# A change to a kernel

A Trainium2 kernel in raw Bass. Each change is traced through the code before it is run; then its result is given, and at the end why.

## The inputs

From the reference program:

~~~python
kernel_name = 'mk_conv_attn_hybrid_d4_conv_nchw128_r4_25f6aa'
~~~

The reference program's inputs, by name, type and shape:

~~~text
x: float32 [16, 32, 16, 16]
L0_conv_w_theta: float32 [4, 32]
L0_conv_w_phi: float32 [4, 32]
L0_conv_w_g: float32 [16, 32]
L0_conv_w_o: float32 [32, 16]
L0_conv_gamma: float32 [1]
L1_conv_gamma: float32 [32]
L1_conv_beta: float32 [32]
L1_conv_W_in: float32 [128, 32]
L1_conv_conv_w: float32 [64, 1, 4]
L1_conv_conv_b: float32 [64]
L1_conv_W_x: float32 [34, 64]
L1_conv_W_dt: float32 [64, 2]
L1_conv_b_dt: float32 [64]
L1_conv_A_log: float32 [64, 16]
L1_conv_D_skip: float32 [64]
L1_conv_W_out: float32 [32, 64]
L1_conv_W_p: float32 [32, 32]
L1_conv_b_p: float32 [32]
L1_conv_s1: float32 [1]
L1_conv_s2: float32 [1]
L2_attn_Wq: float32 [256, 32]
L2_attn_Wk: float32 [256, 32]
L2_attn_Wv: float32 [256, 32]
L2_attn_Wu: float32 [32, 256]
L2_attn_bu: float32 [32]
L2_ffn_router_w: float32 [32, 8]
L2_ffn_router_b: float32 [8]
L2_ffn_expert_w: float32 [8, 32, 32]
L2_ffn_expert_b: float32 [8, 32]
L3_attn_edge_index: int32 [2, 1048576]
L3_attn_edge_values: float32 [1048576]
L3_attn_positions: float32 [65536, 3]
L3_attn_qkv_w: float32 [32, 96]
L3_attn_qkv_b: float32 [96]
L3_attn_proj_w: float32 [32, 32]
L3_attn_proj_b: float32 [32]
L3_attn_gate_w: float32 [4, 1]
L3_attn_gate_b: float32 [4]
L3_ffn_ffn_w1: float32 [33, 19, 32, 128]
L3_ffn_ffn_b1: float32 [33, 19, 128]
L3_ffn_ffn_w2: float32 [33, 19, 128, 32]
L3_ffn_ffn_b2: float32 [33, 19, 32]
L3_ffn_wq: float32 [33, 19, 32, 32]
L3_ffn_wk: float32 [33, 19, 32, 32]
L3_ffn_wv: float32 [33, 19, 32, 32]
L3_ffn_wo: float32 [33, 19, 32, 32]
L3_ffn_attn_mask: bool [33, 19]
L3_ffn_ffn_mask: bool [33, 19]
~~~

## The kernel

This version passes the check below. Parts that the changes do not touch are left out, as marked.

~~~python
from contextlib import ExitStack
from itertools import islice
import concourse.bass as bass
from concourse import mybir
ALU = mybir.AluOpType
ACT = mybir.ActivationFunctionType
F32 = mybir.dt.float32
BF16 = mybir.dt.bfloat16
I32 = mybir.dt.int32
U32 = mybir.dt.uint32
U8 = mybir.dt.uint8
AX_X = mybir.AxisListType.X
AX_XY = mybir.AxisListType.XY
P = 128
C = 32
G = P // C
J = 4
N = 256
NT = J * N
# ... lines 20 to 23 left out
def hybrid_kernel(nc, a, out):
    with ExitStack() as ctx:
        def sb(name, shape, dt=F32):
            return ctx.enter_context(nc.sbuf_tensor(name, shape, dt))
        def sem(name):
            return ctx.enter_context(nc.semaphore(name))
        ps = ctx.enter_context(nc.psum_tensor("ps", [P, 8, HALF], F32))
        def bank(k, n=1):
            return ps[:, k:k + n, :].rearrange("p a b -> p (a b)")
# ... lines 33 to 41 left out
        X = sb("X", [P, NT])
# ... lines 43 to 121 left out
        WT = N // C
# ... lines 123 to 128 left out
        w_vu = sb("w_vu", [P, H2 * C])
        b_u = sb("b_u", [P, 1])
        band = sb("band", [P, 3, C])
        older, upto, after = band[:, 0, :], band[:, 1, :], band[:, 2, :]
# ... lines 133 to 135 left out
        s2_buf = [area(8 + k, 1) for k in range(3)]
        pt_buf = [area(11 + k, 1) for k in range(2)]
        lu_buf = [area(13 + 2 * k, 2).rearrange("p (g m w q) -> p g m w q", g=G, m=WT, w=2) for k in range(2)]
        vm_buf = [area(19 + k, 1) for k in range(4)]
        PAD = C + N
        xpad = work[:, 17 * NT:17 * NT + J * PAD].rearrange("p (j t) -> p j t", t=PAD)
        UNITS = 2 * J
        SEGS = G * WT
        mx2 = sb("mx2", [P, 2, SEGS])
        sm2 = sb("sm2", [P, 2, SEGS])
# ... lines 146 to 171 left out
        CHUNK = 16
# ... lines 173 to 177 left out
        e_row = [area(9 + 4 * k, 2).bitcast(I32) for k in range(3)] + [flat2(dA).bitcast(I32)]
        e_col = [area(11 + 4 * k, 2).bitcast(I32) for k in range(3)] + [flat2(dBu).bitcast(I32)]
# ... lines 180 to 182 left out
        k_a = hC[:, 1, SEG:2 * SEG].bitcast(I32)
        k_b = hC[:, 1, 2 * SEG:3 * SEG].bitcast(I32)
        k_key = hC[:, 1, 3 * SEG:4 * SEG].bitcast(I32)
        seg_bits = b_sb[:, 1, 0:SEG].bitcast(I32)
        top48 = b_sb[:, 1, SEG:SEG + SLOTS]
        d_a = b_sb[:, 1, 320:320 + SLOTS].bitcast(I32)
        d_b = b_sb[:, 1, 384:384 + SLOTS].bitcast(I32)
        d_c = b_sb[:, 1, 448:448 + SLOTS].bitcast(I32)
        d_row = b_sb[:, 1, 512:512 + SLOTS].bitcast(I32)
        d_col = b_sb[:, 1, 576:576 + SLOTS].bitcast(I32)
# ... lines 193 to 197 left out
        weight = sb("weight", [P, 1], I32)
        p_base = sb("p_base", [P, 2], I32)
# ... lines 200 to 208 left out
        g_row = dBu[:, 0, 0:GW].bitcast(I32)
        g_col = dBu[:, 1, 0:GW].bitcast(I32)
        g_x = hC[:, 0, SLOTS * C // 2:SLOTS * C // 2 + GW].bitcast(I32)
        g_u = hC[:, 0, SLOTS * C // 2 + GW:SLOTS * C // 2 + 2 * GW]
        over = sb("over", [P, 2])
        over_i = sb("over_i", [1, 1], I32)
# ... lines 215 to 252 left out
        STEPS = NB * NOPS
# ... lines 254 to 288 left out
        ctrl = sb("ctrl", [1, 1], I32)
# ... lines 290 to 343 left out
        a3_node = sem("a3_node")
        a3_sb = sem("a3_sb")
        at3_sb = sem("at3_sb")
        o3_ps = sem("o3_ps")
        o3_sb = sem("o3_sb")
        p3_ps = sem("p3_ps")
        dma_w2 = sem("dma_w2")
        dma_ex = sem("dma_ex")
# ... lines 352 to 363 stand in the diff
        s2_scale = sem("s2_scale")
        s2_prob = sem("s2_prob")
# ... lines 366 to 371 stand in the diff
        gate_sb = sem("gate_sb")
        gate_ps = sem("gate_ps")
        split_sb = sem("split_sb")
        gate_copied = sem("gate_copied")
        spread_ps = sem("spread_ps")
        gated_sb = sem("gated_sb")
        ex_ps = sem("ex_ps")
        y2_ps = sem("y2_ps")
# ... lines 380 to 442 left out
        def load_w0(names):
            for g in range(G):
                r = slice(C * g, C * g + C)
# ... lines 446 to 448 left out
        def load_wo():
            for g in range(G):
                r = slice(C * g, C * g + C)
# ... lines 452 to 454 left out
        def load_w1():
# ... lines 456 to 460 left out
            for g in range(G):
                r = slice(C * g, C * g + C)
# ... lines 463 to 472 left out
            for v in range(2):
                r = slice(64 * v, 64 * v + 64)
# ... lines 475 to 477 left out
        def load_w2():
# ... lines 479 to 482 left out
            for g in range(G):
                r = slice(C * g, C * g + C)
# ... lines 485 to 492 left out
        def load_w3():
# ... lines 494 to 496 left out
            for g in range(G):
                r = slice(C * g, C * g + C)
# ... lines 499 to 504 left out
                for h in range(H3):
                    c = slice(2 * C + hd * h, 2 * C + hd * h + hd)
                    yield w_v3[r, h, hd * h:hd * h + hd], qkv[:, c]
                h, c = g, slice(2 * C + hd * g, 2 * C + hd * g + hd)
# ... lines 509 to 518 left out
        def step_weight(dst, name, at, copies=G):
            src = a["L3_ffn_" + name].rearrange("b o x y -> (b o) x y")[bass.ds(at, 1), :, :] \
                .rearrange("o x y -> (o x) y")
            return dst, src if copies == 1 else broadcast_rows(src, copies)
        def load_attention_step(at):
            for k, name in enumerate(("wq", "wk", "wv", "wo")):
                yield step_weight(w4[:, k, :], name, at)
        def step_vector(name, at, copies):
            src = a["L3_ffn_" + name].rearrange("b o x -> (b o) x")[bass.ds(at, 1), :].rearrange("o x -> x o")
# ... lines 528 to 551 left out
            def link(ins):
                count[0] += 1
                ins.then_inc(chain, 1)
                eng.wait_ge(chain, count[0])
            return link
        def weigh_planes(eng, k, q):
            r = slice(CHUNK * q, CHUNK * (q + 1))
            return eng.tensor_tensor(plane_hot[k],
                                     col_hot[:, r, :].unsqueeze(2).to_broadcast([P, CHUNK, PLANES, C]),
                                     weighed[:, r, :].unsqueeze(3).to_broadcast([P, CHUNK, PLANES, C]),
                                     ALU.mult)
        def half(h):
            return slice(h * HALF, (h + 1) * HALF)
# ... lines 565 to 569 left out
        def _(sp):
# ... lines 571 to 626 left out
            with ExitStack() as nest:
                i = every_step(nest, sp, active)
                code, attends, feeds = step_flags(sp, active)
                at = (STEPS - (code >> 2)).with_bounds(min_val=0, max_val=STEPS - 1)
                with nc.allow_non_contiguous_dma("small biases"):
                    with sp.If(attends > 0):
                        for dst, src in load_attention_step(at):
# ... lines 634 to 636 left out
                    with sp.If(feeds > 0):
                        dst, src = step_weight(w1_4, "ffn_w1", at)
                        sp.dma_start(dst, src).then_inc(dma_f, 16)
                        hold(sp, ffn_act, FFN_ACT * i + 1)
                        sp.dma_start(b1_4, step_vector("ffn_b1", at, 1)).then_inc(dma_b1, 16)
                        dst, src = step_weight(w2_4, "ffn_w2", at, 1)
                        sp.dma_start(dst, src).then_inc(dma_g, 16)
                        sp.dma_start(b2_4, step_vector("ffn_b2", at, G)).then_inc(dma_g, 16)
# ... lines 645 to 655 left out
        def _(pool):
# ... lines 657 to 674 left out
            link(nc.gpsimd.iota(ops_at[:, :].bitcast(I32), pattern=[[1, NOPS]], base=0, channel_multiplier=0))
# ... lines 676 to 685 left out
            for g in range(G):
                r = slice(C * g, C * g + C)
# ... lines 688 to 710 left out
            for h in range(G):
                r = slice(C * h, C * h + C)
# ... lines 713 to 726 left out
            nc.gpsimd.tensor_copy(pick_state[:, :, :, :],
                                  diag[0:BC, :].rearrange("p (v n) -> p n v", v=2).unsqueeze(3)
                                  .to_broadcast([BC, S, 2, 64])).then_inc(w_rows_sb, 1)
            edge_keys(2)
            pool.wait_ge(w1_dve, 1)
            for v, w in ((0, w_in1), (1, w_in2)):
                last = nc.gpsimd.tensor_tensor(w_taps[:, v, :, :],
                                               w[:, 0:64].unsqueeze(1).to_broadcast([P, TAPS, 64]),
# ... lines 735 to 740 left out
            for h in range(G):
                r = slice(C * h, C * h + C)
                link(nc.gpsimd.affine_select(out=older[r, :], in_=older[r, :], compare_op=ALU.is_gt,
                                             fill=0.0, base=0, pattern=[[1, C]], channel_multiplier=-1))
                link(nc.gpsimd.affine_select(out=upto[r, :], in_=upto[r, :], compare_op=ALU.is_ge,
                                             fill=0.0, base=0, pattern=[[1, C]], channel_multiplier=-1))
                link(nc.gpsimd.affine_select(out=after[r, :], in_=after[r, :], compare_op=ALU.is_gt,
# ... lines 748 to 753 left out
            for g in range(G):
                r = slice(C * g, C * g + C)
# ... lines 756 to 765 left out
            def gather(i, done=gathered):
                nc.gpsimd.indirect_dma_start(
                    out=hit[:, i // C, 0, i % C:i % C + 1], out_offset=None,
                    in_=a["L3_attn_edge_values"].rearrange("(e o) -> e o", o=1),
                    in_offset=bass.IndirectOffsetOnAxis(ap=tab_i[:, i:i + 1], axis=0)).then_inc(done, 16)
# ... lines 771 to 781 left out
            def later_delta(j, quarter):
                r = slice(j * NT + quarter * N, j * NT + (quarter + 1) * N)
# ... lines 784 to 789 left out
            for i in range(J * S):
# ... lines 791 to 795 left out
                if i in GATHER_STEPS:
                    gather(GATHER_STEPS.index(i))
# ... lines 798 to 800 left out
            nc.gpsimd.memset(xpad[:, :, 0:C], 0.0).then_inc(filled, 1)
            def spaced_gather(i):
                pool.wait_ge(gathered, 16 * i)
                gather(i)
# ... lines 805 to 818 left out
            with pool.If(more > 0):
# ... lines 820 to 828 left out
                for i in range(2 * C):
                    gather(i, gathered_again)
                pool.wait_ge(gathered_again, 16 * 2 * C)
            pairs = lambda s: s.rearrange("p (s k) -> p s k", k=C)
            def window_weights(u):
                pool.wait_ge(s2_scale, u + 1)
                nc.gpsimd.tensor_tensor(pairs(s2_buf[u % 3]), pairs(s2_buf[u % 3]),
                                        sm2[:, u % 2, :].unsqueeze(2).to_broadcast([P, SEGS, C]),
                                        ALU.mult).then_inc(s2_prob, 1)
            def window_bands(u):
                src = pt_buf[u % 2].rearrange("p (g m q) -> p g m q", g=G, m=WT)
                dst = lu_buf[u % 2]
# ... lines 841 to 859 stand in the diff
            pool.wait_ge(hit_sb, 1)
            for k in range(2):
                nc.gpsimd.dma_start(bias_dram[k, :].rearrange("(s p c) -> p s c", s=2, c=C),
                                    hit[:, :, k, :]).then_inc(bias_out, 16)
            pool.wait_ge(bias_out, 32)
            for h in range(H3):
                for k, dst in ((0, wgt), (1, msk)):
                    nc.gpsimd.dma_start(dst[C * h:C * h + C, :, 0:C],
# ... lines 868 to 872 left out
            def block_weights(j):
# ... lines 874 to 876 left out
                nc.gpsimd.tensor_tensor(a_, keys[:, :, 0:C], mx3[:, j, :].unsqueeze(2)
                                        .to_broadcast([P, G * BL, C]), ALU.add).then_inc(a3_node, 1)
                pool.wait_ge(a3_node, j + 1)
                nc.gpsimd.tensor_tensor(a_, a_, sm3[:, j, :].unsqueeze(2).to_broadcast([P, G * BL, C]),
# ... lines 881 to 884 left out
        def _(act):
            def edge_floats(c):
                act.wait_ge(dma_e[c], 32)
                last = nc.scalar.activation(e_key[c], e_row[c], ACT.Copy, scale=-65536.0)
                if c > 0:
                    last = nc.scalar.activation(e_col[c].bitcast(F32), e_col[c], ACT.Copy)
# ... lines 891 to 896 left out
            nc.scalar.activation(theta, bank(0, 2), ACT.Copy).then_inc(first_sb, 1)
            act.wait_ge(filled, FILLED["bd"])
            for k, dst, groups in ((0, phi_bd, 2), (1, gp_bd, G)):
                act.wait_ge(pooled, POOLED["g" if k else "phi"])
                for g in range(groups):
                    r = slice(C * g, C * g + C)
                    last = nc.scalar.activation(dst[r, :, g, :], small[r, k, :, :], ACT.Copy)
# ... lines 904 to 906 left out
            nc.scalar.activation(vb, bank(0, 2), ACT.Copy).then_inc(first_sb, 1)
# ... lines 908 to 910 left out
            for h in range(2):
                act.wait_ge(first_ps, FIRST_PS["turned"] + h)
                nc.scalar.activation(pixels(att_t, h), bank(2 * h, 2), ACT.Copy).then_inc(first_sb, 1)
            edge_floats(2)
            n_act = [0]
            def link(ins):
                n_act[0] += 1
                ins.then_inc(act_chain, 1)
                act.wait_ge(act_chain, n_act[0])
# ... lines 920 to 963 left out
            def delta_parts(j):
                r = slice(j * NT, (j + 1) * NT)
# ... lines 966 to 971 left out
            def delta_log(j):
                r = slice(j * NT, (j + 1) * NT)
# ... lines 974 to 976 left out
            def round_part(r):
                act.wait_ge(part_ps, r + 1)
                nc.scalar.activation(c_part[r], bank(6, 2), ACT.Copy).then_inc(part_round, 1)
# ... lines 980 to 983 left out
            nc.scalar.activation(b_rows, bank(4, 2), ACT.Copy).then_inc(b_rows_sb, 1)
# ... lines 985 to 1007 left out
            for k in range(2):
                last = nc.scalar.activation(planes[:, 2 * k:2 * k + 2, :], plane_pair(k), ACT.Copy)
# ... lines 1010 to 1012 left out
            for k in range(2):
                last = nc.scalar.activation(turned[:, 2 * k:2 * k + 2, :], plane_pair(k), ACT.Copy)
# ... lines 1015 to 1020 left out
            for g in range(G):
                r = slice(C * g, C * g + C)
                nc.scalar.activation(w_km[r, :, r], bank(6)[r, 0:H2 * C].rearrange("p (h c) -> p h c", c=C),
                                     ACT.Copy, scale=float(C) ** -0.5)
            nc.scalar.activation(w_vu[:, :], bank(7)[:, 0:H2 * C], ACT.Copy).then_inc(w2_sb, 1)
            norm_steps(3, eps5)
            def first_queries(h):
                act.wait_ge(qm_ps, h + 1)
                nc.scalar.activation(qm[:, 0:2 * WT, h, :], bank(4 + h).rearrange("p (t q) -> p t q", q=C),
                                     ACT.Copy).then_inc(qm_sb, 1)
            def query_pair(k):
                h, i = QM_PAIRS[k]
                act.wait_ge(qm_ps, 4 + k + 1)
# ... lines 1034 to 1056 stand in the diff
            act.wait_ge(lg_shifted, 1)
            nc.scalar.activation(gate[:, :, :], gate[:, :, :], ACT.Exp).then_inc(lg_exp, 1)
            for h in range(2):
                act.wait_ge(gate_ps, h + 1)
                nc.scalar.activation(gate_parts[:, half(h)], bank(h)[0:THIRD, :], ACT.Copy,
                                     scale=-1.0).then_inc(gate_copied, 1)
            nc.scalar.activation(gate_t, bank(0, 2)[THIRD:P, :], ACT.Copy).then_inc(gate_copied, 1)
            norm_steps(5, eps5)
            act.wait_ge(dma_w3, n_w3)
            link(nc.scalar.activation(b_qh[:, :], head_scale[:, :], ACT.Copy, scale=b_q3[:, :]))
# ... lines 1067 to 1080 left out
            def block_out(j):
                act.wait_ge(o3_ps, j + 1)
                nc.scalar.activation(o3[:, j * N:(j + 1) * N], bank(4 + j % 2)[:, 0:N],
                                     ACT.Copy).then_inc(o3_sb, 1)
# ... lines 1085 to 1096 left out
            with ExitStack() as nest:
                i = every_step(nest, act, active)
                code, attends, feeds = step_flags(act, active)
                with act.If(attends > 0):
                    hold(act, attn_pe, ATTN_PE * i + 1)
                    nc.scalar.activation(q4, bank(0, 2), ACT.Copy).then_inc(attn_act, 1)
                    hold(act, attn_pe, ATTN_PE * i + 2)
                    nc.scalar.activation(v4.rearrange("p (g t) -> p g t", g=G), ps[:, 4:8, 0:N],
                                         ACT.Copy).then_inc(attn_act, 1)
# ... lines 1106 to 1114 left out
                    nc.scalar.activation(y4, bank(2, 2), ACT.Copy).then_inc(attn_act, 1)
# ... lines 1116 to 1132 left out
        def _(dve):
# ... lines 1134 to 1137 left out
            def edges(first, end):
                for piece in range(first, end):
                    c, part = piece // (EC // EH), piece % (EC // EH)
                    dve.wait_ge(key_sb, c + 1)
                    for q in range(PICKS):
                        n = slice(8 * (piece * PICKS + q), 8 * (piece * PICKS + q + 1))
                        last = V.max(cand[:, n], e_key[c][:, part * EH + q * SEG:part * EH + (q + 1) * SEG])
                    link(last)
                    for q in range(PICKS):
                        n = slice(8 * (piece * PICKS + q), 8 * (piece * PICKS + q + 1))
# ... lines 1148 to 1163 left out
            for g in (2, 3):
                r = slice(C * g, C * g + C)
# ... lines 1166 to 1172 left out
            seg = lambda t: t.rearrange("p (s m) -> p s m", m=64)
            per_seg = lambda t, h: t[:, 16 * h:16 * h + 16]
            wide = lambda t, h: per_seg(t, h).unsqueeze(2).to_broadcast([P, 16, 64])
            for h in range(2):
                dve.wait_ge(first_ps, FIRST_PS["logits"] + h)
                link(V.tensor_reduce(per_seg(mx0, h), seg(bank(4 + 2 * h, 2)), AX_X, ALU.max))
                V.tensor_tensor(seg(pixels(att, h)), seg(bank(4 + 2 * h, 2)), wide(mx0, h),
                                ALU.subtract).then_inc(shifted0, 1)
            for h in range(2):
                dve.wait_ge(first_sb, FIRST_SB["exp"] + h)
                link(V.tensor_reduce(per_seg(sm0, h), seg(pixels(att, h)), AX_X, ALU.add))
                link(V.reciprocal(per_seg(rs0, h), per_seg(sm0, h)))
                V.tensor_tensor(seg(pixels(att, h)), seg(pixels(att, h)), wide(rs0, h), ALU.mult).then_inc(prob0, 1)
# ... lines 1186 to 1210 left out
            link(V.tensor_reduce(wout_m[:, :], wout_t[:, :], AX_X, ALU.add))
# ... lines 1212 to 1234 left out
            link(V.tensor_tensor(k_b, k_b, cand_i.bitcast(I32), ALU.bitwise_or))
# ... lines 1236 to 1241 left out
            def slot_fields(slots, base, link):
                n = slice(0, slots)
                t = top48[:, n].bitcast(I32)
                link(V.tensor_scalar(d_a[:, n], t, 13, CELLS - 1, ALU.logical_shift_right, ALU.bitwise_and))
                link(V.tensor_scalar(d_b[:, n], t, 8191, None, ALU.bitwise_and))
                link(V.tensor_tensor(d_b[:, n], d_b[:, n], base.to_broadcast([P, slots]), ALU.bitwise_or))
# ... lines 1248 to 1260 left out
                return V.tensor_tensor(col_hot[:, n, :],
                                       rows_at[:, 0:C].unsqueeze(1).to_broadcast([P, slots, C]),
                                       d_col[:, n].unsqueeze(2).to_broadcast([P, slots, C]), ALU.is_equal)
            def hot_rows(k, q):
                for s_ in range(CHUNK):
                    at = CHUNK * q + s_
                    last = V.tensor_scalar(row_hot[k][:, s_, :], rows_at[:, :], d_at[:, at:at + 1], None,
# ... lines 1268 to 1273 left out
            def planes_to_table(dst, base, link, source, room):
                weights = source[:, :, 0:2 * C]
                shares = source[:, :, 2 * C:2 * C * PLANES].rearrange("p g (k c) -> p g k c", c=2 * C)
                inv_i = room[:, 0:G * 2 * C].rearrange("p (g c) -> p g c", g=G).bitcast(I32)
                symbols = room[:, G * 2 * C:G * 2 * C * PLANES].rearrange("p (g k c) -> p g k c", g=G, c=2 * C)
                k3_ = PLANES - 1
                link(V.tensor_scalar(inv_i, weights.bitcast(I32), 23, None, ALU.logical_shift_right))
                link(V.tensor_scalar(inv_i, inv_i, -1, 254, ALU.mult, ALU.add))
                link(V.tensor_scalar(inv_i, inv_i, 23, None, ALU.logical_shift_left))
                link(V.tensor_tensor(symbols, shares, inv_i.bitcast(F32).unsqueeze(2)
                                     .to_broadcast([P, G, k3_, 2 * C]), ALU.mult))
# ... lines 1285 to 1290 left out
                link(V.tensor_tensor(number, number, base.unsqueeze(2).to_broadcast([P, G, 2 * C]), ALU.add))
                link(V.scalar_tensor_tensor(number, weights, 0.0, number, ALU.is_gt, ALU.mult))
                return V.tensor_reduce(dst, number.rearrange("p g c -> p c g"), AX_X, ALU.max)
            sort_slots(k_key.bitcast(F32), SLOTS // 8, link)
            link(V.tensor_reduce(over[:, 0:1], cand.rearrange("p (s e) -> p s e", e=8)[:, :, 7:8]
                                 .rearrange("p s e -> p (s e)"), AX_X, ALU.max))
            link(V.tensor_scalar(over[:, 0:1], over[:, 0:1], FAR, None, ALU.add))
            link(V.tensor_reduce(over[:, 1:2], k_key.bitcast(F32), AX_X, ALU.max))
# ... lines 1299 to 1332 left out
            def gate_group(j):
                r = slice(j * NT, (j + 1) * NT)
# ... lines 1335 to 1405 left out
                    dve.sem_inc(gen_done, 1)
                    assert inside[0] == GEN, inside[0]
                table_indices(flink).then_inc(tab_dve, 1)
            def norm(k):
                for h in range(2):
                    norm_half(k, h, xn).then_inc(normed, 1)
            dve.wait_ge(filled, FILLED["alone"])
            for h in range(2):
# ... lines 1414 to 1430 stand in the diff
                link(V.tensor_reduce(sm2[:, u % 2, :], s2_buf[u % 3].rearrange("p (s k) -> p s k", k=C),
                                     AX_X, ALU.add))
                V.reciprocal(sm2[:, u % 2, :], sm2[:, u % 2, :]).then_inc(s2_scale, 1)
            def window_probs(u):
                dve.wait_ge(s2_prob, u + 1)
# ... lines 1436 to 1460 stand in the diff
                                       ALU.add).then_inc(x_new, 1)
            flat3 = lambda t: t[:, :, :].rearrange("p b k -> p (b k)")
            def bias_and_gates():
                dve.wait_ge(bias_in, 16 * 2 * H3)
                dg = diag[:, :].unsqueeze(1).to_broadcast([P, BL, C])
                link(V.memset(wgt[:, :, C:KN], 1.0))
                link(V.memset(msk[:, :, C:KN], 1.0))
                link(V.tensor_tensor(gate3[:, :, :], wgt[:, :, 0:C], dg, ALU.mult))
# ... lines 1469 to 1482 left out
            wide8 = lambda t: t[:, :].unsqueeze(2).to_broadcast([P, TT * G, E2])
            ranks = rank[:, :].unsqueeze(1).to_broadcast([P, TT * G, E2])
# ... lines 1485 to 1487 left out
            link(V.tensor_tensor(lg[:, :, :].rearrange("p (t g) e -> p t (g e)", g=G),
                                 lps.rearrange("p (t g) e -> p t (g e)", g=G),
                                 rb_all[:, :, :].rearrange("p g e -> p (g e)").unsqueeze(1)
                                 .to_broadcast([P, TT, G * E2]), ALU.add))
            def pick(sel, values, top):
                link(V.tensor_reduce(top[:, :], values, AX_X, ALU.max))
                link(V.tensor_tensor(sel[:, :, :], values, wide8(top), ALU.is_equal))
                link(V.tensor_tensor(sel[:, :, :], sel[:, :, :], ranks, ALU.mult))
                link(V.tensor_reduce(top2[:, :], sel[:, :, :], AX_X, ALU.max))
# ... lines 1497 to 1504 left out
            link(V.tensor_reduce(top1[:, :], gate[:, :, :], AX_X, ALU.add))
# ... lines 1506 to 1524 left out
            def block_keys(jp):
                s = slice(2 * BL * jp, 2 * BL * (jp + 1))
                dve.wait_ge(qkv3_ps, jp + 1)
                src = bank(6 + jp).rearrange("p (s k) -> p s k", k=C)
                link(V.tensor_reduce(mean3[:, s], src, AX_X, ALU.add))
# ... lines 1530 to 1535 left out
            def block_scores(j):
                keys = s3[j].rearrange("p (s k) -> p s k", k=KN)
                dve.wait_ge(s3_ps, j + 1)
                V.tensor_tensor(s3[j].rearrange("p (g x) -> p g x", g=G), ps[:, 0:4, 0:BL * KN],
                                added.unsqueeze(1).to_broadcast([P, G, BL * KN]), ALU.add).then_inc(s3_read, 1)
                dve.wait_ge(s3_read, j + 1)
                link(V.tensor_reduce(mx3[:, j, :], keys, AX_X, ALU.max))
                V.tensor_tensor(keys, keys, mx3[:, j, :].unsqueeze(2).to_broadcast([P, G * BL, KN]),
                                ALU.subtract).then_inc(s3_shift, 1)
            def block_sums(j):
                keys = s3[j].rearrange("p (s k) -> p s k", k=KN)
                dve.wait_ge(s3_exp, j + 1)
                link(V.tensor_reduce(sm3[:, j, :], keys, AX_X, ALU.add))
# ... lines 1549 to 1557 left out
            def last_weights():
# ... lines 1559 to 1562 left out
                link(V.tensor_tensor(a_, keys[:, :, 0:C], mx3[:, j, :].unsqueeze(2)
                                     .to_broadcast([P, G * BL, C]), ALU.add))
                link(V.tensor_tensor(a_, a_, sm3[:, j, :].unsqueeze(2).to_broadcast([P, G * BL, C]), ALU.mult))
            top_codes = area(12, 1)[0:1, 896:896 + NOPS]
            def step_codes():
# ... lines 1568 to 1574 left out
                link(V.tensor_reduce(top_codes, codes.rearrange("p b o -> p o b"), AX_X, ALU.max))
            def find_step(link):
                link(V.max(best8[:, :], h_t[0:1, 0:NOPS]))
                link(V.max_index(best8_i[:, :], best8[:, :], h_t[0:1, 0:NOPS]))
                link(V.tensor_tensor(one_hot[:, :], ops_at[:, :], best8_i[:, 0:1].to_broadcast([1, NOPS]),
# ... lines 1580 to 1583 left out
            def drop_blocks(link):
                link(V.tensor_scalar(later[:, :], code_top[:, :], code8[:, 0:1], None, ALU.is_lt))
                link(V.tensor_tensor(codes_left, codes, later[:, :].unsqueeze(2).to_broadcast([1, NB, NOPS]),
                                     ALU.mult))
                link(V.tensor_reduce(top_codes, codes_left.rearrange("p b o -> p o b"), AX_X, ALU.max))
# ... lines 1589 to 1628 left out
            with ExitStack() as nest:
# ... lines 1630 to 1632 left out
                with dve.If(attends > 0):
# ... lines 1634 to 1637 left out
                    for b in range(B):
                        hold(dve, attn_pe, ATTN_PE * i + 3 + 3 * b)
                        alink(V.tensor_reduce(mx4, bank(0).rearrange("p (h k) -> p h k", h=2), AX_X,
# ... lines 1641 to 1644 left out
                        V.tensor_tensor(p4.rearrange("p (h k) -> p h k", h=2),
                                        p4.rearrange("p (h k) -> p h k", h=2),
                                        mx4.unsqueeze(2).to_broadcast([P, 2, N]),
# ... lines 1648 to 1687 left out
        def _(pe):
# ... lines 1689 to 1727 left out
            for j in range(J):
                if j % 2 == 0:
                    pe.wait_ge(prob0, j // 2 + 1)
                for h in range(2):
                    for q in range(2):
                        at = (2 * j + h) * N + q * P
# ... lines 1734 to 1763 left out
            def input_taps(q):
                part, jp = q // 2, q % 2
                for k in range(TAPS if part == 0 else 1):
                    for v, src, w in ((0, x1, w_in1), (1, x2, w_in2)):
                        for g in range(G):
                            r = slice(C * g, C * g + C)
                            first = k if part == 0 else TAPS - 1
                            last = T.matmul(bank(4 * (1 - jp) + g)[64 * v:64 * v + 64, :],
                                            w_taps[r, v, k, :] if part == 0 else w[r, 64:128],
                                            src[r, 2 * jp:2 * jp + 2, first:first + N], start=(k == 0),
                                            stop=(part == 1 or k == TAPS - 1), skip_group_check=True)
# ... lines 1775 to 1784 left out
            def clear_planes():
                for g in range(G):
                    r = slice(C * g, C * g + C)
                    last = T.matmul(bank(PLANE_BANK[g])[:, 0:2 * P], zero_bf[r, :],
                                    zero_bf[r, :].unsqueeze(1).to_broadcast([C, 2, P]), start=True,
                                    stop=False, skip_group_check=True)
                return last
            def put_chunk(k, ends):
                for s_ in range(CHUNK):
                    for g in range(G):
                        r = slice(C * g, C * g + C)
                        last = T.matmul(bank(PLANE_BANK[g])[:, 0:N], plane_hot[k][r, s_, :, :].rearrange("p k c -> p (k c)"),
                                        row_hot[k][r, s_, :], start=False, stop=(ends and s_ == CHUNK - 1),
                                        skip_group_check=True)
# ... lines 1799 to 1811 left out
            def state_rows(k, at):
                for h in range(2):
                    for j in range(J):
                        last = T.matmul(bank(at + h)[2 * S * j:2 * S * (j + 1), :],
                                        w_rows[:, k, :, :].rearrange("p v n -> p (v n)"),
                                        u_act[:, j * NT + h * HALF:j * NT + (h + 1) * HALF], start=True,
                                        stop=(k == 0), skip_group_check=True)
                return last
            def part_left(r):
                pe.wait_ge(part_round, r)
                for h in range(2):
                    last = T.matmul(bank(6 + h), minus[:, :], c_part[r - 1][:, half(h)], start=False,
                                    stop=r == PARTS - 1, skip_group_check=True)
# ... lines 1825 to 1835 left out
            T.matmul(bank(7)[0:1, HALF - 1:HALF], over[:, 0:1], one_col[:, :], start=True, stop=True,
                     skip_group_check=True)
# ... lines 1838 to 1875 left out
            for h in range(2):
                for w, src in ((skip_1, x1), (skip_2, x2)):
                    T.matmul(bank(h), w, src[:, 2 * h:2 * h + 2, TAPS - 1:], start=(src is x1), stop=False,
                             skip_group_check=True)
            add_state(J * S - 1)
            pe.wait_ge(gated, J)
            for b in range(B):
                j, g = b // G, b % G
                last = T.matmul(bank(j // 2)[C * g:C * g + C, N * (j % 2):N * (j % 2) + N], wout_t[:, :],
                                z_act[:, b * N:(b + 1) * N], start=False, stop=True, skip_group_check=True)
# ... lines 1886 to 1890 left out
            for h in range(H2):
                for g in range(G):
                    r = slice(C * g, C * g + C)
# ... lines 1894 to 1925 left out
            def project(k, h, i):
                return T.matmul(bank(k), w_km[:, h, :], xpad[:, 2 * i:2 * i + 2, C:], start=True, stop=True)
# ... lines 1928 to 1935 left out
            def clear_outputs():
                pe.wait_ge(qm_sb, QM_READY)
                for k in range(2):
                    T.matmul(bank(6 + k), zero_bf[:, :], idle_bf[:, :], start=True, stop=False,
                             skip_group_check=True)
            def unit(u):
                return u // J, u % J
            def unit_scores(u):
# ... lines 1944 to 1950 stand in the diff
                        last = T.matmul(bank(g)[:, 2 * C * m:2 * C * m + 2 * C],
# ... lines 1952 to 1971 stand in the diff
                        q0 = j % 2 * N + m * C
                        last = T.matmul(bank(6 + j // 2)[C * g:C * g + C, q0:q0 + w * C],
                                        vm_buf[u % 4][:, g * N + m * C:g * N + m * C + C],
                                        lu_buf[u % 2][:, g, m, 0:w, :].rearrange("p w q -> p (w q)"), start=False,
# ... lines 1976 to 1996 stand in the diff
            pe.wait_ge(normed, 2 * 3)
            for t in range(TT):
                last = T.matmul(bank(4)[:, t * G * E2:(t + 1) * G * E2], xn[:, t * P:t * P + P],
                                r_bd[:, :, :].rearrange("p g e -> p (g e)"), start=True, stop=True)
            last.then_inc(lg_ps, 1)
            pe.wait_ge(gate_sb, 1)
            for q in range(TT):
                T.matmul(bank(q // 4)[THIRD:P, P * (q % 4):P * (q % 4) + P],
                         gate[:, G * q:G * q + G, :].rearrange("p g e -> p (g e)"), ident[:, :], start=True,
                         stop=True, skip_group_check=True)
            pe.wait_ge(split_sb, 1)
            for q in range(TT):
                last = T.matmul(bank(q // 4)[0:THIRD, P * (q % 4):P * (q % 4) + P],
                                split[:, q, :, :].rearrange("p k e -> p (k e)"), minus[:, :], start=True,
                                stop=True, skip_group_check=True)
# ... lines 2012 to 2048 left out
            def block_scores(j):
                for b in range(BL):
                    for g in range(G):
                        r = slice(C * g, C * g + C)
# ... lines 2053 to 2056 left out
            def block_output(j):
# ... lines 2058 to 2060 left out
                T.matmul(bank(4 + j % 2)[:, 0:N], zero_bf[:, :], idle_bf[:, 0:N], start=True, stop=False,
                         skip_group_check=True)
                for turned_weights in (gate_tr, at3[j % 2]):
                    if turned_weights is not gate_tr:
                        pe.wait_ge(at3_sb, j + 1)
                    for b in range(BL):
                        for g in range(G):
                            v0 = (2 * g + j % 2) * N + b * C
                            k0 = b * C if turned_weights is gate_tr else (g * BL + b) * C
                            last = T.matmul(bank(4 + j % 2)[C * g:C * g + C, b * C:b * C + C],
                                            vm3[j // 2][:, v0:v0 + C], turned_weights[:, k0:k0 + C],
                                            start=False,
                                            stop=(turned_weights is not gate_tr), skip_group_check=True)
# ... lines 2074 to 2107 left out
            def per_batch(k, weight, src):
                for g in range(G):
                    r = slice(C * g, C * g + C)
# ... lines 2111 to 2117 left out
            with ExitStack() as nest:
                i = every_step(nest, pe, active)
                code, attends, feeds = step_flags(pe, active)
                with pe.If(attends > 0):
# ... lines 2122 to 2126 left out
                    for g in range(G):
                        r = slice(C * g, C * g + C)
# ... lines 2129 to 2134 left out
                    for b in range(B):
                        g, j = b // J, b % J
                        r = slice(C * g, C * g + C)
# ... lines 2138 to 2160 left out
                with pe.If(feeds > 0):
# ... lines 2162 to 2166 left out
                    for g in range(G):
                        r = slice(C * g, C * g + C)
# ... lines 2169 to 2219 left out
~~~

## The check

Each version is built for the chip and then run in the instruction-level simulator with its race detector on. The run must end, and the outputs must be finite and agree with the reference within bounds. A version can fail by a data race, a semaphore race, a deadlock, NaN or inf, wrong values, a read of memory that it has not written, or a refusal by the build. The simulator fills memory that was never written with NaN and refuses most reads of bytes that still belong to an earlier tile.

## Change 1, to the kernel above

~~~diff
--- before.py
+++ after.py
@@ -352,12 +352,11 @@
         wu_ready = sem("wu_ready")
         w2_ps = sem("w2_ps")
         w2_sb = sem("w2_sb")
-        s2_copied = sem("s2_copied")
         qm_ps = sem("qm_ps")
         qm_sb = sem("qm_sb")
         s2_ps = sem("s2_ps")
         v2_ps = sem("v2_ps")
-        s2_read = sem("s2_read")
+        s2_merged = sem("s2_merged")
         v2_sb = sem("v2_sb")
         s2_shifted = sem("s2_shifted")
         s2_exp = sem("s2_exp")
@@ -366,6 +365,7 @@
         p2_t = sem("p2_t")
         p2_sb = sem("p2_sb")
         o2_ps = sem("o2_ps")
+        last_bands = sem("last_bands")
         lg_ps = sem("lg_ps")
         lg_shifted = sem("lg_shifted")
         lg_exp = sem("lg_exp")
@@ -841,19 +841,25 @@
                 pool.wait_ge(p2_t, u + 1)
                 if u >= 2:
                     pool.wait_ge(o2_ps, u - 1)
-                nc.gpsimd.tensor_tensor(dst[:, :, :, 0, :], src,
-                                        upto.unsqueeze(1).unsqueeze(1).to_broadcast([P, G, WT, C]), ALU.mult)
+                own = nc.gpsimd.tensor_tensor(dst[:, :, :, 0, :], src,
+                                              upto.unsqueeze(1).unsqueeze(1).to_broadcast([P, G, WT, C]), ALU.mult)
+                if u == UNITS - 2:
+                    own.then_inc(p2_sb, 1)
+                    return
                 nc.gpsimd.tensor_tensor(dst[:, :, 0:WT - 1, 1, :], src[:, :, 1:, :],
                                         after.unsqueeze(1).unsqueeze(1).to_broadcast([P, G, WT - 1, C]),
                                         ALU.mult).then_inc(p2_sb, 1)
             units_gathers = iter(range(EARLY, 2 * C))
-            for u in range(UNITS):
+            for u in range(UNITS - 1):
                 window_weights(u)
                 if u >= 1:
                     window_bands(u - 1)
-                for i in islice(units_gathers, 2 if u % 3 == 1 else 1):
-                    gather(i)
-            window_bands(UNITS - 1)
+                if u < UNITS - 2:
+                    for i in islice(units_gathers, 2 if u % 3 == 1 else 1):
+                        gather(i)
+            window_bands(UNITS - 2)
+            for i in units_gathers:
+                gather(i)
             pool.wait_ge(gathered, 16 * 2 * C)
             nc.gpsimd.tensor_tensor(hit[:, :, 0, :], hit[:, :, 0, :], hit[:, :, 1, :],
                                     ALU.mult).then_inc(hit_sb, 1)
@@ -1034,23 +1040,13 @@
                 nc.scalar.activation(qm[:, 2 * WT * i:2 * WT * (i + 1), h:h + 2, :].rearrange("p t h q -> p h t q"),
                                      bank(6, 2).rearrange("p (h t q) -> p h t q", h=2, q=C),
                                      ACT.Copy).then_inc(qm_sb, 1)
-            def window_keys(u):
-                act.wait_ge(s2_ps, u + 1)
-                if u >= 3:
-                    act.wait_ge(p2_t, u - 2)
-                nc.scalar.activation(s2_buf[u % 3].rearrange("p (s k) -> p s k", k=C),
-                                     bank(0, 4).rearrange("p (s w k) -> p s w k", w=2, k=C)[:, :, 1, :],
-                                     ACT.Copy).then_inc(s2_copied, 1)
             for h in range(4):
                 first_queries(h)
-            window_keys(0)
             for u in range(UNITS):
                 if u < 3:
                     query_pair(2 * u)
                 act.wait_ge(s2_shifted, u + 1)
                 nc.scalar.activation(s2_buf[u % 3], s2_buf[u % 3], ACT.Exp).then_inc(s2_exp, 1)
-                if u < UNITS - 1:
-                    window_keys(u + 1)
                 if u < 3:
                     query_pair(2 * u + 1)
             norm_steps(4, eps5)
@@ -1414,17 +1410,18 @@
                 dve.wait_ge(rstd_sb, 2 * 3 - 1 + h)
                 V.tensor_tensor(xpad[:, 2 * h:2 * h + 2, C:], bank(h).rearrange("p (j t) -> p j t", t=N),
                                 rstd[:, half(h)].rearrange("p (j t) -> p j t", t=N), ALU.mult).then_inc(normed, 1)
+            scores2 = bank(0, 4).rearrange("p (s w k) -> p s w k", w=2, k=C)
             def window_merge(u):
-                seg = s2_buf[u % 3].rearrange("p (s k) -> p s k", k=C)
-                dve.wait_ge(s2_copied, u + 1)
-                V.copy_predicated(seg, older.bitcast(I32).unsqueeze(1).to_broadcast([P, SEGS, C]),
-                                  bank(0, 4).rearrange("p (s w k) -> p s w k", w=2, k=C)[:, :, 0, :]
-                                  ).then_inc(s2_read, 1)
+                dve.wait_ge(s2_ps, u + 1)
+                V.copy_predicated(scores2[:, :, 1, :], older.bitcast(I32).unsqueeze(1).to_broadcast([P, SEGS, C]),
+                                  scores2[:, :, 0, :]).then_inc(s2_merged, 1)
             def window_shift(u):
                 seg = s2_buf[u % 3].rearrange("p (s k) -> p s k", k=C)
-                dve.wait_ge(s2_read, u + 1)
-                link(V.tensor_reduce(mx2[:, u % 2, :], seg, AX_X, ALU.max))
-                V.tensor_tensor(seg, seg, mx2[:, u % 2, :].unsqueeze(2).to_broadcast([P, SEGS, C]),
+                dve.wait_ge(s2_merged, u + 1)
+                link(V.tensor_reduce(mx2[:, u % 2, :], scores2[:, :, 1, :], AX_X, ALU.max))
+                if u >= 3:
+                    dve.wait_ge(p2_t, u - 2)
+                V.tensor_tensor(seg, scores2[:, :, 1, :], mx2[:, u % 2, :].unsqueeze(2).to_broadcast([P, SEGS, C]),
                                 ALU.subtract).then_inc(s2_shifted, 1)
             def window_sums(u):
                 dve.wait_ge(s2_exp, u + 1)
@@ -1436,25 +1433,45 @@
                 if u >= 2:
                     dve.wait_ge(p2_sb, u - 1)
                 V.transpose(pt_buf[u % 2], s2_buf[u % 3]).then_inc(p2_t, 1)
-            def window_values(u, pair):
-                dve.wait_ge(v2_ps, 2 * u + pair + 1)
-                if u >= 4 and pair == 0:
+            def window_values(u):
+                dve.wait_ge(v2_ps, u + 1)
+                if u >= 4:
                     dve.wait_ge(o2_ps, u - 3)
-                for d in range(2):
-                    g = 2 * pair + d
-                    last = V.transpose(vm_buf[u % 4][:, g * N:(g + 1) * N], bank(4 + d)[:, 0:N])
-                last.then_inc(v2_sb, 1)
-            for u in range(UNITS + 2):
+                V.transpose(vm_buf[u % 4], bank(4, 2)).then_inc(v2_sb, 1)
+            def bands_of(u):
+                pairs = [P, G, WT, C]
+                src = pt_buf[u % 2].rearrange("p (g m q) -> p g m q", g=G, m=WT)
+                dst = lu_buf[u % 2]
+                own = lambda: V.tensor_tensor(dst[:, :, :, 0, :], src,
+                                              upto.unsqueeze(1).unsqueeze(1).to_broadcast(pairs), ALU.mult)
+                next_ = lambda: V.tensor_tensor(dst[:, :, 0:WT - 1, 1, :], src[:, :, 1:, :],
+                                                after.unsqueeze(1).unsqueeze(1).to_broadcast([P, G, WT - 1, C]),
+                                                ALU.mult)
+                return own, next_
+            def last_windows():
+                u = UNITS - 1
+                seg = s2_buf[u % 3].rearrange("p (s k) -> p s k", k=C)
+                dve.wait_ge(s2_scale, u + 1)
+                link(V.tensor_tensor(seg, seg, sm2[:, u % 2, :].unsqueeze(2).to_broadcast([P, SEGS, C]), ALU.mult))
+                dve.wait_ge(p2_sb, u - 1)
+                V.transpose(pt_buf[u % 2], s2_buf[u % 3]).then_inc(p2_t, 1)
+                dve.wait_ge(p2_t, u + 1)
+                dve.wait_ge(o2_ps, u - 2)
+                bands_of(u - 1)[1]().then_inc(last_bands, 1)
+                dve.wait_ge(o2_ps, u - 1)
+                own, next_ = bands_of(u)
+                own()
+                next_().then_inc(last_bands, 1)
+            for u in range(UNITS + 1):
                 if u < UNITS:
                     window_merge(u)
-                    window_values(u, 0)
                     window_shift(u)
+                    window_values(u)
                 if 1 <= u <= UNITS:
                     window_sums(u - 1)
                 if u >= 2:
                     window_probs(u - 2)
-                if u < UNITS:
-                    window_values(u, 1)
+            last_windows()
             dve.wait_ge(o2_ps, UNITS)
             for h in range(2):
                 V.scalar_tensor_tensor(X[:, half(h)], bank(6 + h), b_u[:, :], X[:, half(h)], ALU.add,
@@ -1944,7 +1961,7 @@
                 hg, j = unit(u)
                 pe.wait_ge(qm_sb, 4 + u // 2 * 2)
                 if u > 0:
-                    pe.wait_ge(s2_read, u)
+                    pe.wait_ge(s2_shifted, u)
                 for m in range(WT):
                     for g in range(G):
                         r = slice(C * g, C * g + C)
@@ -1952,20 +1969,21 @@
                                         qm[r, j * WT + m, 4 * hg:4 * hg + 4, :].rearrange("p h q -> p (h q)"),
                                         xpad[r, j, m * C:m * C + 2 * C], start=True, stop=True)
                 last.then_inc(s2_ps, 1)
-            def unit_values(u, pair):
+            def unit_values(u):
                 hg, j = unit(u)
-                if u + pair > 0:
-                    pe.wait_ge(v2_sb, 2 * u + pair)
-                for d in range(2):
-                    g = 2 * pair + d
+                if u > 0:
+                    pe.wait_ge(v2_sb, u)
+                for g in range(G):
                     r = slice(C * g, C * g + C)
-                    last = T.matmul(bank(4 + d)[:, 0:N], w_vu[r, 4 * hg * C:4 * (hg + 1) * C],
-                                    xpad[r, j, C:], start=True, stop=True)
+                    last = T.matmul(bank(4, 2)[:, g * N:(g + 1) * N], w_vu[r, 4 * hg * C:4 * (hg + 1) * C],
+                                    xpad[r, j, C:], start=True, stop=True, skip_group_check=True)
                 last.then_inc(v2_ps, 1)
             def unit_output(u):
                 hg, j = unit(u)
-                pe.wait_ge(p2_sb, u + 1)
-                pe.wait_ge(v2_sb, 2 * u + 2)
+                pe.wait_ge(p2_sb, min(u, UNITS - 2) + 1)
+                if u >= UNITS - 2:
+                    pe.wait_ge(last_bands, u - (UNITS - 2) + 1)
+                pe.wait_ge(v2_sb, u + 1)
                 for m in range(WT):
                     w = 2 if m < WT - 1 else 1
                     for g in range(G):
@@ -1976,21 +1994,20 @@
                                         stop=(u == UNITS - 1 and m == WT - 1), skip_group_check=True)
                 last.then_inc(o2_ps, 1)
             unit_scores(0)
-            unit_values(0, 0)
+            unit_values(0)
             for u in range(UNITS):
                 if u < 3:
                     project_pair(2 * u)
-                unit_values(u, 1)
                 if u < UNITS - 1:
                     unit_scores(u + 1)
                 if u < 3:
                     project_pair(2 * u + 1)
+                if u < UNITS - 1:
+                    unit_values(u + 1)
                 if u == 3:
                     clear_outputs()
                 if u >= 3:
                     unit_output(u - 3)
-                if u < UNITS - 1:
-                    unit_values(u + 1, 0)
             for u in range(UNITS - 3, UNITS):
                 unit_output(u)
             stream_norm(4, 3, 4)
~~~

### Trace

1. Hunks in order.
 - Semaphores: `s2_copied` and `s2_read` go; `s2_merged` and `last_bands` come.
 - Pool: `window_bands(6)` makes only the `upto` half; the loop runs u=0..6; leftover gathers follow.
 - ACT: `window_keys` (PSUM banks 0-3 to `s2_buf`) goes.
 - DVE: the merge is done in place in banks 0-3; the shift reads PSUM and writes `s2_buf[u%3]`; values become one transpose of `bank(4, 2)` into `vm_buf[u%4]`; `bands_of` and `last_windows` are new.
 - PE: `unit_scores` waits on `s2_shifted`; `unit_values` writes all four g into banks 4-5; `unit_output` waits change; the loop order changes.

2. Operands of the merge. `V.copy_predicated(scores2[:, :, 1, :], older..., scores2[:, :, 0, :])` has its mask in SBUF and data in PSUM, so one tensor input comes from PSUM. The Trainium skill's PSUM page allows at most one PSUM tensor input and 4-byte writes; the output is fp32. Shapes: 4 banks × 512 = 2048 = 32 segments × 2 × 32, and SEGS = 4 × 8 = 32. The shift takes `scores2` from PSUM and `mx2` from SBUF. Legal.

3. Are banks 0-3 overwritten early? `unit_scores(u)` waits `s2_shifted` ≥ u, which the subtract, the last reader of unit u-1, increments. The reduce before it is joined by `link`, and the merge by `s2_merged`. For u=0 the PE waits `qm_sb` ≥ 4, as before. ACT no longer touches these banks. The line `pe.wait_ge(s2_shifted, u)` settles it.

4. Is `s2_buf[u%3]` free when the shift writes it? At u=3, `dve.wait_ge(p2_t, u - 2)` is p2_t ≥ 1, raised by `window_probs(0)` in DVE trip 2. At u=7 it is p2_t ≥ 5, from `window_probs(4)` in trip 6. For u=0 the write comes after `s2_ps` 1; the previous use of that area is in lines left out, so no more can be said of it.

5. Does DVE and PE order cycle? Trip 0: PE issues scores(0), values(0); DVE merges, shifts, transposes values(0). PE then issues scores(1) after `s2_shifted` 1, and values(1) after `v2_sb` 1.
 Middle, u=4: PE trip 3 issues scores(4) after `s2_shifted` 4, values(4) after `v2_sb` 4, then output(0). DVE values(4) wants `v2_ps` 5 and `o2_ps` 1. Output(0) wants `p2_sb` 1 and `v2_sb` 1; Pool bands(0) needs p2_t 1 and s2_scale 2, both given by DVE trip 2. No cycle.
 Last, u=7: values(7) wants `o2_ps` 4, output(3), which wants `p2_sb` 4, bands(3). Pool reaches that after weights(4), s2_scale 5, DVE trip 5; p2_t 4 comes from trip 5 too. It moves.

6. The tail. DVE trip 8 does sums(7) (s2_scale 8) and probs(6), which waits `s2_prob` 7 from Pool weights(6), and p2_sb 5. `last_windows` waits p2_sb ≥ 6: bands(5) has read `pt_buf[1]`, so the transpose into it is safe. p2_t becomes 8. It waits `o2_ps` ≥ 5, so output(4) has left `lu_buf[0]`, and writes only `w=1` of unit 6. Pool writes `w=0` of the same buffer; the bytes alternate but never coincide. Then `o2_ps` ≥ 6 frees `lu_buf[1]`. Output(5) needs p2_sb 6 and v2_sb 6, so nothing loops back.

7. Output waits: u=5 takes p2_sb 6; u=6 takes p2_sb 7 and last_bands 1; u=7 takes `min(7, 6) + 1` = 7, last_bands 2, v2_sb 8. Increments: p2_sb 7 times (bands 0..6), last_bands twice, v2_sb 8, p2_t 8. All are met. `own()` in the last unit has no increment, but precedes `next_()` on the strict FIFO DVE queue, as one increment on the last of several operations.

8. `sm2[:, u % 2, :]`: sums(7) overwrites what weights(5) read; probs(5) in trip 7 waited s2_prob 6. The scaled `s2_buf` goes through `link` before the transpose. The gathers: `units_gathers` is drained by `for i in units_gathers`, so the total stays 2*C before `gathered` ≥ 16*64. Closed.

9. The transpose `V.transpose(vm_buf[u % 4], bank(4, 2))` covers 1024 fp32 columns in 32×32 blocks, so columns g*256..g*256+255 hold what the four calls gave. `vm_buf` reuse at u≥4 waits `o2_ps` u-3. The PE waits `v2_sb` u before writing banks 4-5 again. No PE/DVE conflict there.

10. PE against PE in `unit_values`. Each matmul has stationary `w_vu[r, 4*hg*C:4*(hg+1)*C]` and moving `xpad[r, j, C:]` with r = 32g..32g+31: K = 32, M = 128. So g selects the row tile, and the output covers all four quadrants. Targets: g=0 gives columns 0-255 of bank 4; g=1 columns 256-511 of bank 4; g=2 and g=3 the halves of bank 5. Does anything order g=0 against g=1? They are issued back to back with no wait; only the last carries an increment.
 The skill's TensorE page says matmuls in different row groups run concurrently, starting about 4 ns apart. Its PSUM page says different row tiles may not access one PSUM bank at the same time, that software must synchronise them, and that measured runs raise a collision at four or more columns in one bank × quadrant, disjoint columns or not. Here 256 columns stream from row tile 0 and row tile 1 into bank 4, in every quadrant.

11. Did the old code have this? It wrote `bank(4 + d)[:, 0:N]`, row tiles 2*pair and 2*pair+1 into separate banks, with `v2_sb` between pairs. `unit_scores` uses `bank(g)`, `put_chunk` uses `PLANE_BANK[g]`, and `input_taps` gives each g its own bank. So the change removes a separation that the printed row-tiled code keeps. `skip_group_check=True` only concerns the accumulation-group check and orders nothing. Zeroed written-bits do no harm: each matmul is a whole group, start and stop, so values alone would be right.

12. Weighing. The semaphore counts, buffer reuse, gathers and operand rules hold. The one fault is in the new `unit_values`: two row tiles write one bank with nothing between them, at the first unit, ahead of anything else in the changed section. The remaining doubt is whether the simulator counts two matmuls of one queue as a conflict; if it takes queue order as enough, the version would pass. Forecast: a PSUM bank conflict on banks 4 and 5.

Verdict before the run: it fails with a data race (chance of passing: 42 in 100).

### Result

The version failed with a data race.

~~~text
PsumBankConflict: PSUM bank conflict (core 0): PE WRITE(ps) and the earlier PE WRITE(ps) both use PSUM bank 4, partitions 0-31, and nothing orders them: the earlier instruction is PE instruction #811 and engine PE is only synchronized with PE instructions through #778. PSUM collision: two Tensor Engine matmuls from different row tiles (stationary operands at SBUF partitions 0 and 32, tiling mode 32x128) write the same PSUM bank quadrant (partitions 0-127 and 0-127) without ordering. The PE array runs different row tiles of one tiling mode concurrently; on trn2 this is NRT error 1004 (PSUM_COLLISION) at 4 or more fp32 columns per matmul and silently wrong sums at 1-2 columns.
Prior Instruction I-5482 :  PE Matmult out=[dt.float32@ps_set+2048:[[4096, 128], [1, 256]]] in=[dt.float32@work_set+17440:[[23552, 32], [1, 256]], dt.float32@w_vu_set:[[256, 32], [1, 128]]] start_tensor_calc=True stop_tensor_calc=True tile_size=(32, 128) tile_position=(0, 0) 
Current Instruction I-5483 :  PE Matmult out=[dt.float32@ps_set+2304:[[4096, 128], [1, 256]]] in=[dt.float32@work_set+771104:[[23552, 32], [1, 256]], dt.float32@w_vu_set+8192:[[256, 32], [1, 128]]] start_tensor_calc=True stop_tensor_calc=True tile_size=(32, 128) tile_position=(32, 0) 
~~~

## Trying a fix

Step 10 found this: #811 is g=0 of `unit_values`, row tile 0; the current matmul is g=1, row tile 32, both in bank 4. Bank 5 repeats it. Each bank needs a completed wait between its two row tiles; `v2_ps` can count both halves, keeping the single transpose.

~~~diff
--- before.py
+++ after.py
@@ -1435,5 +1435,5 @@
                 V.transpose(pt_buf[u % 2], s2_buf[u % 3]).then_inc(p2_t, 1)
             def window_values(u):
-                dve.wait_ge(v2_ps, u + 1)
+                dve.wait_ge(v2_ps, 2 * u + 2)
                 if u >= 4:
                     dve.wait_ge(o2_ps, u - 3)
@@ -1974,9 +1974,12 @@
                 if u > 0:
                     pe.wait_ge(v2_sb, u)
-                for g in range(G):
-                    r = slice(C * g, C * g + C)
-                    last = T.matmul(bank(4, 2)[:, g * N:(g + 1) * N], w_vu[r, 4 * hg * C:4 * (hg + 1) * C],
-                                    xpad[r, j, C:], start=True, stop=True, skip_group_check=True)
-                last.then_inc(v2_ps, 1)
+                for d in range(2):
+                    if d > 0:
+                        pe.wait_ge(v2_ps, 2 * u + 1)
+                    for g in (d, d + 2):
+                        r = slice(C * g, C * g + C)
+                        last = T.matmul(bank(4, 2)[:, g * N:(g + 1) * N], w_vu[r, 4 * hg * C:4 * (hg + 1) * C],
+                                        xpad[r, j, C:], start=True, stop=True, skip_group_check=True)
+                    last.then_inc(v2_ps, 1)
             def unit_output(u):
                 hg, j = unit(u)
~~~

Row tiles 0 and 64 write banks 4 and 5; after their completion, row tiles 32 and 96 write the other halves. `v2_ps` gains two counts per unit, and DVE waits for 2u + 2, so it reads both halves. The self-wait depends only on issued matmuls and cannot cycle. The remaining risk is a hidden fault in the changed tail, chiefly how the detector treats Pool and DVE writing alternating blocks of `lu_buf[0]`. Chance of passing: 85 in 100.

The patched version passed the check.

The pass confirms that the `v2_ps` wait between the two halves orders the row tiles in banks 4 and 5, and that the `lu_buf[0]` risk named in the forecast did not show in the simulator; the patched version was not run on a chip. It cures the fault. It gives up the overlap of g = 0 and 2 with g = 1 and 3, and keeps the single transpose. Neither hunk was tested alone.

## Why change 1 failed

The deciding rule stands on the Trainium skill's PSUM page and in the message: different row tiles of one tiling mode may not write one bank and quadrant at the same time, and software must order them. Before the change, `bank(4 + d)` kept the two row tiles of a pair in separate banks, and `v2_sb` stood between the pairs. A chip would be harmed too: the page measures error 1004 at four or more columns (this kernel on a chip: not run).

The trace in hindsight. Step 10 decided it, and step 11 rightly found the separation that the old banks gave. One overreach in step 10: "measured runs raise a collision at four or more columns in one bank × quadrant, disjoint columns or not"; the page's measured disjoint-column cases pair two different engines, and its row-tile measurement does not mention disjoint columns. The message shows that the simulator applies the rule to disjoint columns, here 0-255 against 256-511. The doubt in step 12, whether queue order on the PE is enough for the simulator, is settled: it is not across row tiles of one tiling mode. Step 4 left the earlier use of `s2_buf` open because its lines are left out. The patched version keeps the in-place merge and `last_windows`, and passes the simulator with them.

To carry over. When a change packs several row-tiled matmuls (such as K = 32 here) into fewer PSUM banks, list the row tile and the bank of each, and look for a completion wait or an explicit drain between any two different row tiles of one tiling mode that share a bank and quadrant; disjoint columns and queue order do not suffice.
